# A change to a kernel

A Trainium2 kernel in raw Bass. Each change is traced through the code before it is run; then its result is given, and at the end why.

## The inputs

The reference program's inputs, by name, type and shape:

~~~text
dense_ctx: float32 [512, 16]
ids: int32 [512, 39]
tbl_0: float32 [125000, 16]
tbl_1: float32 [125000, 16]
tbl_2: float32 [125000, 16]
tbl_3: float32 [12500, 16]
tbl_4: float32 [12500, 16]
tbl_5: float32 [12500, 16]
tbl_6: float32 [125000, 16]
tbl_7: float32 [12500, 16]
tbl_8: float32 [125000, 16]
tbl_9: float32 [12500, 16]
tbl_10: float32 [1250, 16]
tbl_11: float32 [12500, 16]
tbl_12: float32 [125000, 16]
tbl_13: float32 [1000, 16]
tbl_14: float32 [12500, 16]
tbl_15: float32 [125000, 16]
tbl_16: float32 [12500, 16]
tbl_17: float32 [125000, 16]
tbl_18: float32 [125000, 16]
tbl_19: float32 [125000, 16]
tbl_20: float32 [125000, 16]
tbl_21: float32 [125000, 16]
tbl_22: float32 [125000, 16]
tbl_23: float32 [125000, 16]
tbl_24: float32 [1250, 16]
tbl_25: float32 [1000, 16]
tbl_26: float32 [1250, 16]
tbl_27: float32 [1000, 16]
tbl_28: float32 [1000, 16]
tbl_29: float32 [12500, 16]
tbl_30: float32 [12500, 16]
tbl_31: float32 [1000, 16]
tbl_32: float32 [1000, 16]
tbl_33: float32 [1000, 16]
tbl_34: float32 [1250, 16]
tbl_35: float32 [1000, 16]
tbl_36: float32 [1000, 16]
tbl_37: float32 [1000, 16]
tbl_38: float32 [12500, 16]
W_top1: float32 [400, 512]
b_top1: float32 [512]
W_top2: float32 [512, 256]
b_top2: float32 [256]
W_top3: float32 [256, 1]
L0_rec_W0: float32 [128, 1521]
L0_rec_b0: float32 [128]
L0_rec_W1: float32 [128, 4992]
L0_rec_b1: float32 [128]
L0_rec_W2: float32 [128, 4992]
L0_rec_b2: float32 [128]
~~~

## The kernel

This version passes the check below.

~~~python
from contextlib import ExitStack
import concourse.bass as bass
from concourse import mybir
B, F, D, H = 512, 39, 16, 128
P = 128
COLS = 512
TILES_PER_GROUP = COLS // P
GROUPS = B * D // COLS
TILES = GROUPS * TILES_PER_GROUP
GB = COLS // D
TB = P // D
QUARTERS = B // P
FD = F * D
J1 = F + 1
SHIFTS = F // 2 + 1
PER_BLOCK = P // F
BLOCKS = -(-SHIFTS // PER_BLOCK)
ROWS = [F * min(PER_BLOCK, SHIFTS - PER_BLOCK * b) for b in range(BLOCKS)]
PAIRS = PER_BLOCK * F
LO = 64
STACK = LO + F
UNITS = COLS // H
CHUNKS = -(-F // UNITS)
WIDTH = [min(UNITS, F - UNITS * c) for c in range(CHUNKS)]
T_BANKS = 5
ACT_CHUNKS = [0, 1, 3, 4, 6, 7, 9]
DVE_CHUNKS = [c for c in range(CHUNKS) if c not in ACT_CHUNKS]
NA, ND = len(ACT_CHUNKS), len(DVE_CHUNKS)
RED = 4
HR = H // RED
X0_COPIES = 5
W2_SLOT = 5
W2_LOADS = -(-F // W2_SLOT)
W2_SLOTS = 3
PIECES = [(0, 2), (2, 3), (3, 4)]
TOP1, TOP2 = 512, 256
M1, M2 = TOP1 // P, TOP2 // P
SEL_AT = [8 + 3 * b for b in range(BLOCKS)]
PAIR_AT = [11 + 3 * b for b in range(BLOCKS)]
def tower_program(nc, ids, tables, dense_t, pair_a, pair_b, w1, w2, b0, b1, b2,
                  top1, top_b1, top2, top_b2, top3, select, consts, out):
    f32, f32r, i32 = mybir.dt.float32, mybir.dt.float32r, mybir.dt.int32
    ALU = mybir.AluOpType
    ACT = mybir.ActivationFunctionType
    AX = mybir.AxisListType
    ctx = ExitStack()
    with ctx:
        def sb(name, shape, dt=f32):
            return ctx.enter_context(nc.sbuf_tensor(name, shape, dt))
        def pb(name, shape):
            return ctx.enter_context(nc.psum_tensor(name, shape, f32))
        def sem(name):
            return ctx.enter_context(nc.semaphore(name))
        idx = sb("idx", [P, QUARTERS * F], i32)
        emb = sb("emb", [P, 2, FD])
        emb_dram = nc.dram_tensor("emb_scratch", (B, FD), f32, kind="Internal").ap()
        rep = sb("rep", [PAIRS, COLS])
        raw = sb("raw", [STACK, COLS])
        stack = sb("stack", [STACK, COLS], f32r)
        x0t = sb("x0t", [P, TILES_PER_GROUP, J1])
        diag = sb("diag", [P, 2, TB, J1])
        pairs = sb("pairs", [PAIRS, 2, COLS])
        x1 = sb("x1", [P, COLS])
        x1_hi = sb("x1_hi", [P, COLS], f32r)
        x1_lo = sb("x1_lo", [P, COLS], f32r)
        prod = sb("prod", [P, 2, J1, H])
        x2 = sb("x2", [P, 2, H])
        G = sb("G", [P, J1, B])
        w1_hi = sb("w1_hi", [P, F * H], f32r)
        w1_lo = sb("w1_lo", [P, F * H], f32r)
        w2_ring = sb("w2_ring", [P, W2_SLOTS, W2_SLOT * H])
        w_pair = sb("w_pair", [PAIRS, BLOCKS, H])
        sel = sb("sel", [STACK, BLOCKS * PAIRS + J1], f32r)
        mask = sb("mask", [P, TB])
        z0 = sb("z0", [P, B])
        z2 = sb("z2", [P, B])
        dense = sb("dense", [D, B])
        bias = sb("bias", [P, 2 + M1 + M2])
        bias16 = sb("bias16", [P, 1])
        w3 = sb("w3", [P, M2])
        y = sb("y", [1, B])
        flat_g = G[:, :, :].rearrange("p j b -> p (j b)")
        w1_raw = flat_g[:, 0:F * H]
        at = F * H
        pair_a_raw = flat_g[0:PAIRS, at:at + BLOCKS * H]
        at += BLOCKS * H
        pair_b_raw = flat_g[0:PAIRS, at:at + BLOCKS * H]
        at += BLOCKS * H
        sel_raw = flat_g[0:STACK, at:at + BLOCKS * PAIRS + J1]
        flat_p = prod[:, :, :, :].rearrange("p a j h -> p (a j h)")
        wt1 = flat_p[:, 0:4 * TOP1].rearrange("p (c n) -> p c n", c=4)
        wt2 = flat_p[:, 4 * TOP1:4 * TOP1 + M1 * TOP2].rearrange("p (c n) -> p c n", c=M1)
        at = 4 * TOP1 + M1 * TOP2
        h1 = flat_p[:, at:at + M1 * B].rearrange("p (c n) -> p c n", c=M1)
        at += M1 * B
        h2 = flat_p[:, at:at + M2 * B].rearrange("p (c n) -> p c n", c=M2)
        t_bank = [pb(f"t_bank{i}", [P, COLS]) for i in range(T_BANKS)]
        sel_bank = pb("sel_bank", [P, COLS])
        x1_bank = pb("x1_bank", [P, COLS])
        small_bank = pb("small_bank", [P, COLS])
        g_psum = small_bank[:, 0:TB * J1].rearrange("p (b j) -> p b j", b=TB)
        x0t_psum = small_bank[:, TB * J1:TB * J1 + J1]
        ids_loaded = sem("ids_loaded")
        w_loaded = sem("w_loaded")
        small_loaded = sem("small_loaded")
        raw_zeroed = sem("raw_zeroed")
        ones_set = sem("ones_set")
        bias16_ready = sem("bias16_ready")
        gathered = [sem(f"gathered{q}") for q in range(QUARTERS)]
        emb_stored = [sem(f"emb_stored{q}") for q in range(QUARTERS)]
        w_split_hi = sem("w_split_hi")
        w_split_lo = sem("w_split_lo")
        sel_ready = sem("sel_ready")
        wpair_ready = sem("wpair_ready")
        x0_loaded = sem("x0_loaded")
        stack_hi = sem("stack_hi")
        stack_lo = sem("stack_lo")
        x0t_mm = sem("x0t_mm")
        x0t_ready = sem("x0t_ready")
        sel_mm = sem("sel_mm")
        pair_ready = sem("pair_ready")
        pair_mm = sem("pair_mm")
        x1_ready = sem("x1_ready")
        x1_hi_ready = sem("x1_hi_ready")
        x1_lo_ready = sem("x1_lo_ready")
        z0_ready = sem("z0_ready")
        t_mm = sem("t_mm")
        act_scaled = sem("act_scaled")
        dve_scaled = sem("dve_scaled")
        summed = sem("summed")
        diag_ready = sem("diag_ready")
        g_mm = sem("g_mm")
        g_copied = sem("g_copied")
        w2_loaded = [sem(f"w2_loaded{i}") for i in range(W2_SLOTS)]
        w2_used = sem("w2_used")
        z2_ready = sem("z2_ready")
        top_loaded = sem("top_loaded")
        top_mm = sem("top_mm")
        h_ready = sem("h_ready")
        y_ready = sem("y_ready")
        y_stored = sem("y_stored")
        block = ctx.enter_context(nc.Block())
        def scaled_before(t, c):
            tile, chunk = (t, c - T_BANKS) if c >= T_BANKS else (t - 1, c - T_BANKS + CHUNKS)
            if chunk in ACT_CHUNKS:
                return act_scaled, tile * NA + (ACT_CHUNKS.index(chunk) + 1)
            return dve_scaled, tile * ND + (DVE_CHUNKS.index(chunk) + 1)
        @block.sync
        def _(sp):
            sp.dma_start(idx[:, :].rearrange("p (q f) -> p q f", q=QUARTERS),
                         ids.rearrange("(q p) f -> p q f", p=P)).then_inc(ids_loaded, 16)
            sp.dma_start(sel_raw, select).then_inc(w_loaded, 16)
            sp.dma_start(pair_a_raw, pair_a).then_inc(w_loaded, 16)
            sp.dma_start(pair_b_raw, pair_b).then_inc(w_loaded, 16)
            sp.dma_start(w1_raw, w1).then_inc(w_loaded, 16)
            for slot in range(2):
                sp.dma_start(prod[:, slot, F, :], b1.to_broadcast([P, H])).then_inc(small_loaded, 16)
            sp.dma_start(mask[:, :], consts).then_inc(small_loaded, 16)
            sp.dma_start(bias[:, 0:1], b0).then_inc(small_loaded, 16)
            sp.dma_start(bias[:, 1:2], b2).then_inc(small_loaded, 16)
            sp.dma_start(bias[:, 2:2 + M1], top_b1).then_inc(small_loaded, 16)
            sp.dma_start(bias[:, 2 + M1:], top_b2).then_inc(small_loaded, 16)
            sp.dma_start(w3[:, :], top3).then_inc(small_loaded, 16)
            sp.dma_start(dense[:, :], dense_t).then_inc(small_loaded, 16)
            for i in range(W2_SLOTS):
                sp.dma_start(w2_ring[:, i, :], w2[:, i * W2_SLOT * H:(i + 1) * W2_SLOT * H]).then_inc(w2_loaded[i], 16)
            sp.wait_ge(raw_zeroed, 1)
            def load_x0(g):
                src = emb_dram[bass.ds(g * GB, GB), :].rearrange("b (f d) -> f b d", d=D)
                for dst, row in ((rep, 0), (rep, F), (rep, 2 * F), (raw, 0), (raw, LO)):
                    sp.dma_start(dst[row:row + F, :].rearrange("f (b d) -> f b d", d=D), src).then_inc(x0_loaded, 16)
            for q in range(QUARTERS):
                sp.wait_ge(emb_stored[q], 16)
                if q == 0:
                    load_x0(0)
                with sp.Fori(max(q * GROUPS // QUARTERS, 1), (q + 1) * GROUPS // QUARTERS) as g:
                    sp.wait_ge(pair_ready, g * BLOCKS)
                    sp.wait_ge(stack_lo, g)
                    load_x0(g)
            sp.wait_ge(summed, TILES * RED)
            for c in range(3):
                sp.dma_start(wt1[:, c, :], top1[c * P:(c + 1) * P, :]).then_inc(top_loaded, 16)
            sp.dma_start(wt1[0:D, 3, :], top1[3 * P:3 * P + D, :]).then_inc(top_loaded, 16)
            sp.dma_start(wt2, top2.rearrange("(c p) n -> p c n", p=P)).then_inc(top_loaded, 16)
            for i in range(W2_SLOTS, W2_LOADS):
                n = min(W2_SLOT, F - i * W2_SLOT)
                sp.wait_ge(w2_used, i - W2_SLOTS + 1)
                sp.dma_start(w2_ring[:, i % W2_SLOTS, 0:n * H],
                             w2[:, i * W2_SLOT * H:(i * W2_SLOT + n) * H]).then_inc(w2_loaded[i % W2_SLOTS], 16)
            sp.wait_ge(y_ready, 1)
            sp.dma_start(out.rearrange("b o -> o b"), y[:, :]).then_inc(y_stored, 16)
            sp.wait_ge(y_stored, 16)
        @block.gpsimd
        def _(pool):
            pool.memset(raw[:, :], 0.0).then_inc(raw_zeroed, 1)
            pool.memset(x0t[:, :, :], 1.0).then_inc(ones_set, 1)
            pool.wait_ge(ids_loaded, 16)
            def gather(q, f):
                if q >= 2 and f == 0:
                    pool.wait_ge(emb_stored[q - 2], 16)
                pool.indirect_dma_start(
                    out=emb[:, q % 2, f * D:(f + 1) * D], out_offset=None, in_=tables[f],
                    in_offset=bass.IndirectOffsetOnAxis(ap=idx[:, q * F + f:q * F + f + 1], axis=0),
                ).then_inc(gathered[q], 16)
            def store(q):
                pool.wait_ge(gathered[q], 16 * F)
                pool.dma_start(emb_dram[q * P:(q + 1) * P, :], emb[:, q % 2, :]).then_inc(emb_stored[q], 16)
            def diagonal(t, slot, first):
                pool.wait_ge(x0t_ready, t + 1)
                if not first:
                    pool.wait_ge(g_mm, t - 1)
                pool.tensor_tensor(
                    diag[:, slot % 2, :, :],
                    x0t[:, slot:slot + 1, :].to_broadcast([P, TB, J1]),
                    mask[:, :].unsqueeze(2).to_broadcast([P, TB, J1]), ALU.mult).then_inc(diag_ready, 1)
            for f in range(F):
                gather(0, f)
            store(0)
            pool.wait_ge(small_loaded, 16 * 9)
            per_quarter = TILES // QUARTERS
            share = -(-F // (per_quarter - 1))
            for q in range(QUARTERS - 1):
                for i in range(per_quarter):
                    for f in range(i * share, min((i + 1) * share, F)):
                        gather(q + 1, f)
                    if i * share < F <= (i + 1) * share:
                        store(q + 1)
                    t = q * per_quarter + i
                    diagonal(t, t % TILES_PER_GROUP, t < 2)
            with pool.Fori(GROUPS - GROUPS // QUARTERS, GROUPS) as g:
                for s in range(TILES_PER_GROUP):
                    diagonal(g * TILES_PER_GROUP + s, s, False)
        @block.tensor
        def _(pe):
            def select_pairs(g, b):
                if b == 0:
                    pe.wait_ge(stack_lo, g + 1)
                if not (b == 0 and isinstance(g, int) and g == 0):
                    pe.wait_ge(pair_ready, g * BLOCKS + b)
                pe.matmul(sel_bank[0:ROWS[b], :], sel[:, b * PAIRS:b * PAIRS + ROWS[b]], stack[:, :],
                          start=True, stop=True).then_inc(sel_mm, 1)
            def pair_product(g, b):
                pe.wait_ge(pair_ready, g * BLOCKS + (b + 1))
                if b == 0 and not (isinstance(g, int) and g == 0):
                    pe.wait_ge(x1_ready, g)
                pe.matmul(x1_bank[:, :], w_pair[0:ROWS[b], b, :], pairs[0:ROWS[b], b % 2, :],
                          start=b == 0, stop=b == BLOCKS - 1).then_inc(pair_mm, 1)
            def transpose_x0(g, s, copied=None):
                if s == 0:
                    pe.wait_ge(stack_lo, g + 1)
                if not (s == 0 and isinstance(g, int) and g == 0):
                    pe.wait_ge(x0t_ready, g * TILES_PER_GROUP + s)
                if copied is not None:
                    pe.wait_ge(g_copied, copied)
                pe.matmul(x0t_psum, stack[:, s * P:(s + 1) * P], sel[:, BLOCKS * PAIRS:],
                          start=True, stop=True).then_inc(x0t_mm, 1)
            def g_product(t, slot, transposed):
                pe.wait_ge(summed, (t + 1) * RED)
                pe.wait_ge(diag_ready, t + 1)
                pe.wait_ge(x0t_ready, transposed)
                if not (isinstance(t, int) and t == 0):
                    pe.wait_ge(g_copied, t)
                pe.matmul(small_bank[:, 0:TB * J1], x2[:, slot % 2, :],
                          diag[:, slot % 2, :, :].rearrange("p b j -> p (b j)"),
                          start=True, stop=True).then_inc(g_mm, 1)
            def t_chunk(t, s, c, first_tile):
                if not (first_tile and c < T_BANKS):
                    pe.wait_ge(*scaled_before(t, c))
                cols = slice(c * COLS, c * COLS + WIDTH[c] * H)
                acc = t_bank[c % T_BANKS][:, 0:WIDTH[c] * H]
                hi, lo = x1_hi[:, s * P:(s + 1) * P], x1_lo[:, s * P:(s + 1) * P]
                pe.matmul(acc, hi, w1_hi[:, cols], start=True, stop=False)
                pe.matmul(acc, hi, w1_lo[:, cols], start=False, stop=False)
                pe.matmul(acc, lo, w1_hi[:, cols], start=False, stop=True).then_inc(t_mm, 1)
            def group(g, first=False, last=False):
                for s in range(TILES_PER_GROUP):
                    t = g * TILES_PER_GROUP + s
                    piece = 0 if s < 2 else s - 1
                    pe.wait_ge(x1_lo_ready, g * len(PIECES) + (piece + 1))
                    for c in range(CHUNKS):
                        p = s * CHUNKS + c
                        t_chunk(t, s, c, first and s == 0)
                        if p == 2:
                            transpose_x0(g, TILES_PER_GROUP - 1, None if first else t - 2)
                        if c == 5 and not (first and s < 2):
                            ahead = 0 if last else max(s - 1, 0)
                            g_product(t - 2, s, (g + 1) * TILES_PER_GROUP + ahead)
                        if not last:
                            if c == 8 and s > 0:
                                transpose_x0(g + 1, s - 1, None if first and s < 2 else t - 1)
                            if p in SEL_AT:
                                select_pairs(g + 1, SEL_AT.index(p))
                            if p in PAIR_AT:
                                pair_product(g + 1, PAIR_AT.index(p))
            pe.wait_ge(sel_ready, 1)
            pe.wait_ge(wpair_ready, 1)
            for b in range(BLOCKS):
                select_pairs(0, b)
                if b < TILES_PER_GROUP - 1:
                    transpose_x0(0, b)
                if b > 0:
                    pair_product(0, b - 1)
            pair_product(0, BLOCKS - 1)
            pe.wait_ge(w_split_lo, 1)
            group(0, first=True)
            with pe.Fori(1, GROUPS - 1) as g:
                group(g)
            group(GROUPS - 1, last=True)
            g_product(TILES - 2, 0, TILES)
            g_product(TILES - 1, 1, TILES)
            pe.wait_ge(g_copied, TILES)
            for j in range(F):
                i, k = j // W2_SLOT, j % W2_SLOT
                if k == 0:
                    pe.wait_ge(w2_loaded[i % W2_SLOTS], 16 * (i // W2_SLOTS + 1))
                mm = pe.matmul(t_bank[0][:, :], w2_ring[:, i % W2_SLOTS, k * H:(k + 1) * H], G[:, j, :],
                               start=j == 0, stop=j == F - 1)
                if k == W2_SLOT - 1 or j == F - 1:
                    mm.then_inc(w2_used, 1)
            pe.wait_ge(top_loaded, 16 * 5)
            pe.wait_ge(z0_ready, GROUPS)
            feats = [z0[:, :], G[:, F, :], dense[:, :], z2[:, :]]
            weights = [(0, P), (1, P), (3, D), (2, P)]
            for m in range(M1):
                for n in range(3):
                    w, k = weights[n]
                    pe.matmul(t_bank[1 + m][:, :], wt1[0:k, w, m * P:(m + 1) * P], feats[n],
                              start=n == 0, stop=False)
            pe.wait_ge(z2_ready, 1)
            for m in range(M1):
                pe.matmul(t_bank[1 + m][:, :], wt1[:, 2, m * P:(m + 1) * P], feats[3],
                          start=False, stop=True).then_inc(top_mm, 1)
            for m in range(M2):
                for c in range(M1):
                    pe.wait_ge(h_ready, c + 1)
                    mm = pe.matmul((sel_bank, x1_bank)[m][:, :], wt2[:, c, m * P:(m + 1) * P], h1[:, c, :],
                                   start=c == 0, stop=c == M1 - 1)
                mm.then_inc(top_mm, 1)
            for m in range(M2):
                pe.wait_ge(h_ready, M1 + m + 1)
                mm = pe.matmul(small_bank[0:1, :], w3[:, m:m + 1], h2[:, m, :], start=m == 0, stop=m == M2 - 1)
            mm.then_inc(top_mm, 1)
        @block.scalar
        def _(act):
            def copy_x0t(g, s, first):
                t = g * TILES_PER_GROUP + s
                act.wait_ge(x0t_mm, t + 1)
                if not first:
                    prev = t - TILES_PER_GROUP
                    act.wait_ge(act_scaled, (prev + 1) * NA)
                    act.wait_ge(dve_scaled, (prev + 1) * ND)
                    act.wait_ge(diag_ready, prev + 1)
                act.activation(x0t[:, s, 0:F], x0t_psum[:, 0:F], ACT.Copy).then_inc(x0t_ready, 1)
            def split_x0_hi(g, first):
                act.wait_ge(x0_loaded, (g + 1) * (16 * X0_COPIES))
                if not first:
                    act.wait_ge(x0t_mm, g * TILES_PER_GROUP)
                    act.wait_ge(sel_mm, g * BLOCKS)
                act.activation(stack[:, :], raw[:, :], ACT.Copy).then_inc(stack_hi, 1)
            def bias_x1(g, first):
                act.wait_ge(pair_mm, (g + 1) * BLOCKS)
                if not first:
                    act.wait_ge(x1_lo_ready, g * len(PIECES))
                    act.wait_ge(z0_ready, g)
                act.activation(x1[:, :], x1_bank[:, :], ACT.Identity, bias=bias[:, 0:1]).then_inc(x1_ready, 1)
            def split_x1_hi(g, i, first):
                a, b = PIECES[i]
                act.wait_ge(x1_ready, g + 1)
                if not first:
                    act.wait_ge(t_mm, (g - 1) * (TILES_PER_GROUP * CHUNKS) + b * CHUNKS)
                act.activation(x1_hi[:, a * P:b * P], x1[:, a * P:b * P], ACT.Copy).then_inc(x1_hi_ready, 1)
            def copy_g(t, g, s):
                act.wait_ge(g_mm, t + 1)
                act.activation(G[:, :, bass.ds(g * GB + s * TB, TB)].rearrange("p j b -> p b j"),
                               g_psum, ACT.Copy).then_inc(g_copied, 1)
            def scale_chunk(t, s, c, first):
                act.wait_ge(t_mm, t * CHUNKS + (c + 1))
                if c == ACT_CHUNKS[0]:
                    act.wait_ge(x0t_ready, t + 1)
                    if not (first and s < 2):
                        act.wait_ge(summed, (t - 1) * RED)
                for u in range(WIDTH[c]):
                    j = c * UNITS + u
                    last = act.activation(prod[:, s % 2, j, :], t_bank[c % T_BANKS][:, u * H:(u + 1) * H],
                                          ACT.Copy, scale=x0t[:, s, j:j + 1])
                last.then_inc(act_scaled, 1)
            def group(g, first=False, last=False):
                for s in range(TILES_PER_GROUP):
                    t = g * TILES_PER_GROUP + s
                    for c in ACT_CHUNKS:
                        scale_chunk(t, s, c, first)
                        if s == 0 and c == 0:
                            split_x1_hi(g, 2, first)
                        if s == 0 and c == 3:
                            copy_x0t(g, TILES_PER_GROUP - 1, first)
                        if c == 6 and not (first and s < 2):
                            copy_g(t - 2, g if s >= 2 else g - 1, (s - 2) % TILES_PER_GROUP)
                        if not last:
                            if s == 0 and c == 4:
                                split_x0_hi(g + 1, False)
                            if s > 0 and c == 9:
                                copy_x0t(g + 1, s - 1, False)
                            if s == 3 and c == 0:
                                bias_x1(g + 1, False)
                                split_x1_hi(g + 1, 0, False)
                            if s == 3 and c == 1:
                                split_x1_hi(g + 1, 1, False)
            act.wait_ge(w_loaded, 16 * 4)
            act.activation(sel[:, :], sel_raw, ACT.Copy).then_inc(sel_ready, 1)
            act.activation(w1_hi[:, :], w1_raw, ACT.Copy).then_inc(w_split_hi, 1)
            act.wait_ge(ones_set, 1)
            act.wait_ge(small_loaded, 16 * 9)
            split_x0_hi(0, True)
            for s in range(TILES_PER_GROUP - 1):
                copy_x0t(0, s, True)
            bias_x1(0, True)
            split_x1_hi(0, 0, True)
            split_x1_hi(0, 1, True)
            group(0, first=True)
            with act.Fori(1, GROUPS - 1) as g:
                group(g)
            group(GROUPS - 1, last=True)
            copy_g(TILES - 2, GROUPS - 1, 2)
            copy_g(TILES - 1, GROUPS - 1, 3)
            act.wait_ge(bias16_ready, 1)
            act.wait_ge(w2_used, W2_LOADS)
            act.activation(z2[:, :], t_bank[0][:, :], ACT.Identity, bias=bias16[:, 0:1]).then_inc(z2_ready, 1)
            for m in range(M1):
                act.wait_ge(top_mm, m + 1)
                act.activation(h1[:, m, :], t_bank[1 + m][:, :], ACT.Relu, bias=bias[:, 2 + m:3 + m]).then_inc(h_ready, 1)
            for m in range(M2):
                act.wait_ge(top_mm, M1 + m + 1)
                act.activation(h2[:, m, :], (sel_bank, x1_bank)[m][:, :], ACT.Relu,
                               bias=bias[:, 2 + M1 + m:3 + M1 + m]).then_inc(h_ready, 1)
            act.wait_ge(top_mm, M1 + M2 + 1)
            act.activation(y[:, :], small_bank[0:1, :], ACT.Copy).then_inc(y_ready, 1)
        @block.vector
        def _(dve):
            def split_x0_lo(g):
                dve.wait_ge(stack_hi, g + 1)
                dve.tensor_tensor(stack[LO:STACK, :], raw[LO:STACK, :], stack[LO:STACK, :],
                                  ALU.subtract).then_inc(stack_lo, 1)
            def form_pairs(g, b, first):
                dve.wait_ge(sel_mm, g * BLOCKS + (b + 1))
                if not (first and b < 2):
                    dve.wait_ge(pair_mm, g * BLOCKS + max(b - 1, 0))
                dve.tensor_tensor(pairs[0:ROWS[b], b % 2, :], sel_bank[0:ROWS[b], :], rep[0:ROWS[b], :],
                                  ALU.mult).then_inc(pair_ready, 1)
            def split_x1_lo(g, i):
                a, b = PIECES[i]
                dve.wait_ge(x1_hi_ready, g * len(PIECES) + (i + 1))
                dve.tensor_tensor(x1_lo[:, a * P:b * P], x1[:, a * P:b * P], x1_hi[:, a * P:b * P],
                                  ALU.subtract).then_inc(x1_lo_ready, 1)
            def sum_z0(g):
                dve.wait_ge(x1_ready, g + 1)
                dve.tensor_reduce(z0[:, bass.ds(g * GB, GB)],
                                  x1[:, :].rearrange("p (b d) -> p b d", d=D), AX.X, ALU.add)\
                   .then_inc(z0_ready, 1)
            def scale_chunk(t, s, c, first):
                dve.wait_ge(t_mm, t * CHUNKS + (c + 1))
                if c == DVE_CHUNKS[0]:
                    dve.wait_ge(x0t_ready, t + 1)
                    if not (first and s < 2):
                        dve.wait_ge(summed, (t - 1) * RED)
                j, n = c * UNITS, WIDTH[c]
                dve.tensor_tensor(prod[:, s % 2, j:j + n, :],
                                  t_bank[c % T_BANKS][:, 0:n * H].rearrange("p (j h) -> p j h", h=H),
                                  x0t[:, s, j:j + n].unsqueeze(2).to_broadcast([P, n, H]),
                                  ALU.mult).then_inc(dve_scaled, 1)
            def sum_over_j(t, slot, i, first):
                if i == 0:
                    dve.wait_ge(act_scaled, (t + 1) * NA)
                    dve.wait_ge(dve_scaled, (t + 1) * ND)
                    if not first:
                        dve.wait_ge(g_mm, t - 1)
                h = slice(i * HR, (i + 1) * HR)
                dve.tensor_reduce(x2[:, slot % 2, h], prod[:, slot % 2, :, h].rearrange("p j h -> p h j"),
                                  AX.X, ALU.add).then_inc(summed, 1)
            def group(g, first=False, last=False):
                for s in range(TILES_PER_GROUP):
                    t = g * TILES_PER_GROUP + s
                    for c in range(CHUNKS):
                        p = s * CHUNKS + c
                        if c in DVE_CHUNKS:
                            scale_chunk(t, s, c, first)
                        if not last:
                            if p in SEL_AT:
                                form_pairs(g + 1, SEL_AT.index(p), False)
                            if p == 5:
                                split_x0_lo(g + 1)
                            if p == 32:
                                split_x1_lo(g + 1, 0)
                            if p == 33:
                                split_x1_lo(g + 1, 1)
                            if p == 35:
                                sum_z0(g + 1)
                        if p == 2:
                            split_x1_lo(g, 2)
                        if c in (3, 5, 6, 8) and not (first and s == 0):
                            sum_over_j(t - 1, s + 1, (3, 5, 6, 8).index(c), first and s < 3)
            dve.wait_ge(w_loaded, 16 * 4)
            dve.tensor_tensor(w_pair[:, :, :].rearrange("p c h -> p (c h)"), pair_a_raw, pair_b_raw,
                              ALU.add).then_inc(wpair_ready, 1)
            dve.wait_ge(w_split_hi, 1)
            dve.tensor_tensor(w1_lo[:, :], w1_raw, w1_hi[:, :], ALU.subtract).then_inc(w_split_lo, 1)
            dve.wait_ge(small_loaded, 16 * 9)
            dve.tensor_scalar(bias16[:, :], bias[:, 1:2], float(D), None, ALU.mult).then_inc(bias16_ready, 1)
            split_x0_lo(0)
            for b in range(BLOCKS):
                form_pairs(0, b, True)
            split_x1_lo(0, 0)
            split_x1_lo(0, 1)
            sum_z0(0)
            group(0, first=True)
            with dve.Fori(1, GROUPS - 1) as g:
                group(g)
            group(GROUPS - 1, last=True)
            for i in range(RED):
                sum_over_j(TILES - 1, 1, i, False)
def kernel(**inputs):
    import numpy as np
    import concourse.bacc as _bacc
    from concourse.bass_utils import run_bass_kernel_spmd as _run
    w0 = np.asarray(inputs["L0_rec_W0"]).reshape(H, F, F)
    zero = np.zeros((F, H), w0.dtype)
    def shifted(w, first):
        wide = np.concatenate([w, w], axis=1).reshape(F * 2 * F, H)
        rows = [wide[s:s + (F - 1) * (2 * F + 1) + 1:2 * F + 1] for s in range(SHIFTS)]
        if not first:
            rows[0] = zero
        rows += [zero] * (BLOCKS * PER_BLOCK - SHIFTS)
        return np.ascontiguousarray(np.stack(rows).reshape(BLOCKS, PAIRS, H).transpose(1, 0, 2)).reshape(PAIRS, BLOCKS * H)
    def by_k(w):
        return np.ascontiguousarray(np.asarray(w).reshape(H, F, H).transpose(2, 1, 0)).reshape(H, F * H)
    select = np.zeros((STACK, BLOCKS * PAIRS + J1), np.float32)
    for row in (0, LO):
        for s in range(SHIFTS):
            for j in range(F):
                select[row + (j + s) % F, s * F + j] = 1.0
        for j in range(F):
            select[row + j, BLOCKS * PAIRS + j] = 1.0
    same = np.zeros((P, TB), np.float32)
    for p in range(P):
        same[p, p // D] = 1.0
    arrays = {
        "ids": np.ascontiguousarray(inputs["ids"]),
        "dense_t": np.ascontiguousarray(np.asarray(inputs["dense_ctx"]).T),
        "pair_a": shifted(w0.transpose(1, 2, 0), True),
        "pair_b": shifted(w0.transpose(2, 1, 0), False),
        "w1": by_k(inputs["L0_rec_W1"]),
        "w2": by_k(inputs["L0_rec_W2"]),
        "b0": np.asarray(inputs["L0_rec_b0"]).reshape(H, 1),
        "b1": np.asarray(inputs["L0_rec_b1"]).reshape(1, H),
        "b2": np.asarray(inputs["L0_rec_b2"]).reshape(H, 1),
        "top1": np.ascontiguousarray(inputs["W_top1"]),
        "top_b1": np.ascontiguousarray(np.asarray(inputs["b_top1"]).reshape(M1, P).T),
        "top2": np.ascontiguousarray(inputs["W_top2"]),
        "top_b2": np.ascontiguousarray(np.asarray(inputs["b_top2"]).reshape(M2, P).T),
        "top3": np.ascontiguousarray(np.asarray(inputs["W_top3"]).reshape(M2, P).T),
        "select": select,
        "consts": same,
    }
    for f in range(F):
        arrays[f"tbl_{f}"] = np.ascontiguousarray(inputs[f"tbl_{f}"])
    nc = _bacc.Bacc("TRN2", target_bir_lowering=False, num_devices=1)
    aps = {n: nc.dram_tensor(f"in_{n}", a.shape, mybir.dt.from_np(a.dtype), kind="ExternalInput").ap()
           for n, a in arrays.items()}
    out = nc.dram_tensor("out_y", (B, 1), mybir.dt.float32, kind="ExternalOutput").ap()
    tables = [aps.pop(f"tbl_{f}") for f in range(F)]
    tower_program(nc, tables=tables, out=out, **aps)
    r = _run(nc, [{f"in_{n}": a for n, a in arrays.items()}], core_ids=[0])
    return r.results[0]["out_y"]
~~~

## The check

Each version is built for the chip and then run in the instruction-level simulator with its race detector on. The run must end, and the outputs must be finite and agree with the reference within bounds. A version can fail by a data race, a semaphore race, a deadlock, NaN or inf, wrong values, a read of memory that it has not written, or a refusal by the build. The simulator fills memory that was never written with NaN and refuses most reads of bytes that still belong to an earlier tile.

## Change 1, to the kernel above

~~~diff
--- before.py
+++ after.py
@@ -32,11 +32,13 @@
 W2_SLOT = 5
 W2_LOADS = -(-F // W2_SLOT)
 W2_SLOTS = 3
-PIECES = [(0, 2), (2, 3), (3, 4)]
+PIECES = [(0, 3), (3, 4)]
+FOLD = 8
 TOP1, TOP2 = 512, 256
 M1, M2 = TOP1 // P, TOP2 // P
-SEL_AT = [8 + 3 * b for b in range(BLOCKS)]
-PAIR_AT = [11 + 3 * b for b in range(BLOCKS)]
+SEL_AT = [6 + 4 * b for b in range(BLOCKS)]
+PAIR_AT = [9 + 4 * b for b in range(BLOCKS)]
+SUM_AT = (3, 4, 6, 7)
 def tower_program(nc, ids, tables, dense_t, pair_a, pair_b, w1, w2, b0, b1, b2,
                   top1, top_b1, top2, top_b2, top3, select, consts, out):
     f32, f32r, i32 = mybir.dt.float32, mybir.dt.float32r, mybir.dt.int32
@@ -99,7 +101,7 @@
         x1_bank = pb("x1_bank", [P, COLS])
         small_bank = pb("small_bank", [P, COLS])
         g_psum = small_bank[:, 0:TB * J1].rearrange("p (b j) -> p b j", b=TB)
-        x0t_psum = small_bank[:, TB * J1:TB * J1 + J1]
+        x0t_psum = t_bank[(CHUNKS - 1) % T_BANKS][:, WIDTH[-1] * H:WIDTH[-1] * H + J1]
         ids_loaded = sem("ids_loaded")
         w_loaded = sem("w_loaded")
         small_loaded = sem("small_loaded")
@@ -128,6 +130,7 @@
         act_scaled = sem("act_scaled")
         dve_scaled = sem("dve_scaled")
         summed = sem("summed")
+        folded = sem("folded")
         diag_ready = sem("diag_ready")
         g_mm = sem("g_mm")
         g_copied = sem("g_copied")
@@ -213,6 +216,12 @@
                     diag[:, slot % 2, :, :],
                     x0t[:, slot:slot + 1, :].to_broadcast([P, TB, J1]),
                     mask[:, :].unsqueeze(2).to_broadcast([P, TB, J1]), ALU.mult).then_inc(diag_ready, 1)
+            def fold(t, slot):
+                ends = 2 * FOLD // UNITS
+                pool.wait_ge(act_scaled, t * NA + sum(c < ends for c in ACT_CHUNKS))
+                pool.wait_ge(dve_scaled, t * ND + sum(c < ends for c in DVE_CHUNKS))
+                pool.tensor_tensor(prod[:, slot % 2, FOLD:2 * FOLD, :], prod[:, slot % 2, FOLD:2 * FOLD, :],
+                                   prod[:, slot % 2, 0:FOLD, :], ALU.add).then_inc(folded, 1)
             for f in range(F):
                 gather(0, f)
             store(0)
@@ -227,9 +236,11 @@
                         store(q + 1)
                     t = q * per_quarter + i
                     diagonal(t, t % TILES_PER_GROUP, t < 2)
+                    fold(t, t)
             with pool.Fori(GROUPS - GROUPS // QUARTERS, GROUPS) as g:
                 for s in range(TILES_PER_GROUP):
                     diagonal(g * TILES_PER_GROUP + s, s, False)
+                    fold(g * TILES_PER_GROUP + s, s)
         @block.tensor
         def _(pe):
             def select_pairs(g, b):
@@ -245,27 +256,24 @@
                     pe.wait_ge(x1_ready, g)
                 pe.matmul(x1_bank[:, :], w_pair[0:ROWS[b], b, :], pairs[0:ROWS[b], b % 2, :],
                           start=b == 0, stop=b == BLOCKS - 1).then_inc(pair_mm, 1)
-            def transpose_x0(g, s, copied=None):
-                if s == 0:
-                    pe.wait_ge(stack_lo, g + 1)
-                if not (s == 0 and isinstance(g, int) and g == 0):
-                    pe.wait_ge(x0t_ready, g * TILES_PER_GROUP + s)
-                if copied is not None:
-                    pe.wait_ge(g_copied, copied)
+            def transpose_x0(s):
                 pe.matmul(x0t_psum, stack[:, s * P:(s + 1) * P], sel[:, BLOCKS * PAIRS:],
                           start=True, stop=True).then_inc(x0t_mm, 1)
-            def g_product(t, slot, transposed):
+            def g_product(t, slot):
                 pe.wait_ge(summed, (t + 1) * RED)
                 pe.wait_ge(diag_ready, t + 1)
-                pe.wait_ge(x0t_ready, transposed)
                 if not (isinstance(t, int) and t == 0):
                     pe.wait_ge(g_copied, t)
                 pe.matmul(small_bank[:, 0:TB * J1], x2[:, slot % 2, :],
                           diag[:, slot % 2, :, :].rearrange("p b j -> p (b j)"),
                           start=True, stop=True).then_inc(g_mm, 1)
-            def t_chunk(t, s, c, first_tile):
+            def t_chunk(t, s, c, first_tile, last):
                 if not (first_tile and c < T_BANKS):
                     pe.wait_ge(*scaled_before(t, c))
+                if c == CHUNKS - 1 - T_BANKS and not first_tile:
+                    pe.wait_ge(x0t_ready, t + (TILES_PER_GROUP - 1) + (0 if last else 1))
+                if c == CHUNKS - 1 and not last:
+                    transpose_x0(s)
                 cols = slice(c * COLS, c * COLS + WIDTH[c] * H)
                 acc = t_bank[c % T_BANKS][:, 0:WIDTH[c] * H]
                 hi, lo = x1_hi[:, s * P:(s + 1) * P], x1_lo[:, s * P:(s + 1) * P]
@@ -275,19 +283,13 @@
             def group(g, first=False, last=False):
                 for s in range(TILES_PER_GROUP):
                     t = g * TILES_PER_GROUP + s
-                    piece = 0 if s < 2 else s - 1
-                    pe.wait_ge(x1_lo_ready, g * len(PIECES) + (piece + 1))
+                    pe.wait_ge(x1_lo_ready, g * len(PIECES) + (1 if s < 3 else 2))
                     for c in range(CHUNKS):
                         p = s * CHUNKS + c
-                        t_chunk(t, s, c, first and s == 0)
-                        if p == 2:
-                            transpose_x0(g, TILES_PER_GROUP - 1, None if first else t - 2)
+                        t_chunk(t, s, c, first and s == 0, last)
                         if c == 5 and not (first and s < 2):
-                            ahead = 0 if last else max(s - 1, 0)
-                            g_product(t - 2, s, (g + 1) * TILES_PER_GROUP + ahead)
+                            g_product(t - 2, s)
                         if not last:
-                            if c == 8 and s > 0:
-                                transpose_x0(g + 1, s - 1, None if first and s < 2 else t - 1)
                             if p in SEL_AT:
                                 select_pairs(g + 1, SEL_AT.index(p))
                             if p in PAIR_AT:
@@ -296,8 +298,10 @@
             pe.wait_ge(wpair_ready, 1)
             for b in range(BLOCKS):
                 select_pairs(0, b)
-                if b < TILES_PER_GROUP - 1:
-                    transpose_x0(0, b)
+                if b < TILES_PER_GROUP:
+                    if b > 0:
+                        pe.wait_ge(x0t_ready, b)
+                    transpose_x0(b)
                 if b > 0:
                     pair_product(0, b - 1)
             pair_product(0, BLOCKS - 1)
@@ -306,8 +310,8 @@
             with pe.Fori(1, GROUPS - 1) as g:
                 group(g)
             group(GROUPS - 1, last=True)
-            g_product(TILES - 2, 0, TILES)
-            g_product(TILES - 1, 1, TILES)
+            g_product(TILES - 2, 0)
+            g_product(TILES - 1, 1)
             pe.wait_ge(g_copied, TILES)
             for j in range(F):
                 i, k = j // W2_SLOT, j % W2_SLOT
@@ -390,32 +394,30 @@
                     for c in ACT_CHUNKS:
                         scale_chunk(t, s, c, first)
                         if s == 0 and c == 0:
-                            split_x1_hi(g, 2, first)
-                        if s == 0 and c == 3:
-                            copy_x0t(g, TILES_PER_GROUP - 1, first)
+                            split_x1_hi(g, 1, first)
+                        if c == 1:
+                            if s > 0 and not last:
+                                copy_x0t(g + 1, s - 1, False)
+                            if s == 0 and not first:
+                                copy_x0t(g, TILES_PER_GROUP - 1, False)
                         if c == 6 and not (first and s < 2):
                             copy_g(t - 2, g if s >= 2 else g - 1, (s - 2) % TILES_PER_GROUP)
                         if not last:
-                            if s == 0 and c == 4:
+                            if s == 0 and c == 1:
                                 split_x0_hi(g + 1, False)
-                            if s > 0 and c == 9:
-                                copy_x0t(g + 1, s - 1, False)
-                            if s == 3 and c == 0:
+                            if s == 3 and c == 4:
                                 bias_x1(g + 1, False)
                                 split_x1_hi(g + 1, 0, False)
-                            if s == 3 and c == 1:
-                                split_x1_hi(g + 1, 1, False)
             act.wait_ge(w_loaded, 16 * 4)
             act.activation(sel[:, :], sel_raw, ACT.Copy).then_inc(sel_ready, 1)
             act.activation(w1_hi[:, :], w1_raw, ACT.Copy).then_inc(w_split_hi, 1)
             act.wait_ge(ones_set, 1)
             act.wait_ge(small_loaded, 16 * 9)
             split_x0_hi(0, True)
-            for s in range(TILES_PER_GROUP - 1):
+            for s in range(TILES_PER_GROUP):
                 copy_x0t(0, s, True)
             bias_x1(0, True)
             split_x1_hi(0, 0, True)
-            split_x1_hi(0, 1, True)
             group(0, first=True)
             with act.Fori(1, GROUPS - 1) as g:
                 group(g)
@@ -471,10 +473,11 @@
                 if i == 0:
                     dve.wait_ge(act_scaled, (t + 1) * NA)
                     dve.wait_ge(dve_scaled, (t + 1) * ND)
+                    dve.wait_ge(folded, t + 1)
                     if not first:
                         dve.wait_ge(g_mm, t - 1)
                 h = slice(i * HR, (i + 1) * HR)
-                dve.tensor_reduce(x2[:, slot % 2, h], prod[:, slot % 2, :, h].rearrange("p j h -> p h j"),
+                dve.tensor_reduce(x2[:, slot % 2, h], prod[:, slot % 2, FOLD:, h].rearrange("p j h -> p h j"),
                                   AX.X, ALU.add).then_inc(summed, 1)
             def group(g, first=False, last=False):
                 for s in range(TILES_PER_GROUP):
@@ -486,18 +489,16 @@
                         if not last:
                             if p in SEL_AT:
                                 form_pairs(g + 1, SEL_AT.index(p), False)
-                            if p == 5:
+                            if p == 2:
                                 split_x0_lo(g + 1)
-                            if p == 32:
+                            if p == 37:
                                 split_x1_lo(g + 1, 0)
-                            if p == 33:
-                                split_x1_lo(g + 1, 1)
-                            if p == 35:
+                            if p == 39:
                                 sum_z0(g + 1)
                         if p == 2:
-                            split_x1_lo(g, 2)
-                        if c in (3, 5, 6, 8) and not (first and s == 0):
-                            sum_over_j(t - 1, s + 1, (3, 5, 6, 8).index(c), first and s < 3)
+                            split_x1_lo(g, 1)
+                        if c in SUM_AT and not (first and s == 0):
+                            sum_over_j(t - 1, s + 1, SUM_AT.index(c), first and s < 3)
             dve.wait_ge(w_loaded, 16 * 4)
             dve.tensor_tensor(w_pair[:, :, :].rearrange("p c h -> p (c h)"), pair_a_raw, pair_b_raw,
                               ALU.add).then_inc(wpair_ready, 1)
@@ -509,7 +510,6 @@
             for b in range(BLOCKS):
                 form_pairs(0, b, True)
             split_x1_lo(0, 0)
-            split_x1_lo(0, 1)
             sum_z0(0)
             group(0, first=True)
             with dve.Fori(1, GROUPS - 1) as g:
~~~

### Trace

1. Hunks in order.
 - `PIECES` becomes two pieces, (0,3) and (3,4); `FOLD = 8`; `SEL_AT` = 6,10,…,30; `PAIR_AT` = 9,13,…,33; `SUM_AT` = 3,4,6,7.
 - `x0t_psum` moves from `small_bank` to `t_bank[4][:, 384:424]`.
 - New semaphore `folded`; Pool `fold` adds `prod` rows 0:8 into rows 8:16, called after each `diagonal`.
 - `transpose_x0` loses all its waits; `g_product` loses its `x0t_ready` wait; `t_chunk` gets an `x0t_ready` wait at c==4 and the transpose at c==9.
 - PE `group` and its prologue are rearranged: four transposes come in the prologue.
 - ACT `group`: `split_x1_hi`, `copy_x0t`, `split_x0_hi` and `bias_x1` move.
 - DVE: `sum_over_j` waits `folded` and reduces `FOLD:`; the splits move to p = 2, 37 and 39.

2. Constants: CHUNKS=10, WIDTH[9]=3, J1=40, BLOCKS=7, GROUPS=16, TILES=64, NA=7, ND=3. Columns 384:424 lie inside the 512-column bank and beside chunk 9's 0:384. DVE chunks are 2, 5 and 8, in banks 2, 0 and 3, so bank 4 (chunks 4 and 9) is shared by PE and ACT only.

3. Fold. Rows 0:16 are chunks 0 to 3: ACT chunks 0, 1, 3 give `t * NA + 3`, and DVE chunk 2 gives `t * ND + 1`. Both waits match. The operands are SBUF tensors, legal for Pool, and the output equals the first input element for element. Could tile t+2 overwrite the slot during the fold? Both engines wait `summed, (t' - 1) * RED` with t'=t+2, and `sum_over_j(t)` first waits `folded, t + 1`. Rows 8:40 then hold all terms, with row 39 the preset bias. This closes.

4. Does Pool order block anything? `fold(t-1)` follows `diagonal(t-1)`, which waits `g_mm` ≥ t-2, that is `g_product(t-3)`, issued in tile t-1 at c==5. DVE asks for `folded` ≥ t only in tile t at c==3. For the gather, share=3, so `store(1)` comes at i=12 after `fold(11)` and before `diagonal(12)`. ACT needs group 4's rows in tile 12 at c==1; `fold(11)` needs only tile 11's early chunks. No cycle.

5. Stack. `split_x0_hi(g+1)` waits `x0t_mm` ≥ 4(g+1). The prologue plus groups 0 to g-1 issue exactly 4+4g transposes, so that count is reached. In group g the transpose at tile 0's c==9 has no `stack_lo` wait of its own, but `select_pairs(g+1, 0)` at p=6 waits `stack_lo, g + 2` earlier on the PE queue. The prologue's first transpose likewise follows `select_pairs(0,0)`.

6. x1 pieces. `bias_x1(g+1)` at tile 3, c==4 (p=34) follows PE's last pair product at p=33; it waits `x1_lo_ready` ≥ 2(g+1) and `z0_ready`. `split_x1_hi(g+1,0)` waits for three tiles' chunks, 40g+30. Piece 1 waits 40g of the following group, all four tiles. The `x1_lo` rewrite follows through `x1_hi_ready`. PE waits 2g+1 for s<3 and 2g+2 for s=3. Closed.

7. Pairs. `form_pairs` b=2 at p=14 needs pair product 0, issued at p=9; b=6 at p=30 needs product 4, at p=25. DVE and PE advance without a cycle.

8. Bank 4 between PE and ACT. Can `copy_x0t` read while chunk 9's matmuls write the same bank? The copy stands after `scale_chunk` for c==1 of the next tile, whose wait is `t_mm` ≥ 10t+2. That includes chunk 9 of tile t-1. In the prologue the copies precede `split_x1_hi(0,0)`, and PE waits `x1_lo_ready` before group 0. Closed on that side.

9. The next overwrite is chunk 4 of the following tile, columns 0:512. Its guard is `pe.wait_ge(x0t_ready, t + (TILES_PER_GROUP - 1) + (0 if last else 1))`. Copies by position: prologue 4; t=1 makes the fifth, and the guard asks 5; t=2 asks 6 and t=3 asks 7; t=4 (group 1, s=0, `copy_x0t(1,3)`) makes the eighth, and the guard asks 8. A middle trip, t=30, asks 34, and `copy_x0t(8,1)` is the 34th. These fit.

10. Last group, `last=True`, t=60. The transpose for tile 63 was written to bank 4 at tile 59, c==9. Its copy is `copy_x0t(g, TILES_PER_GROUP - 1, False)`, made by ACT in tile 60 at c==1, and it is number 64. The guard at t=60, c==4 asks only 60+3+0 = 63, already reached by `copy_x0t(15,2)` in tile 59. Is there another order? `scaled_before(60,4)` is chunk 9 of tile 59, count 420 of `act_scaled`; ACT reaches it before chunks 0 and 1 of tile 60 and so before the copy. PE's chunks 0 to 3 wait on chunks 5 to 8 of tile 59. `x1_lo_ready` ≥ 31 is older still, and the last group issues no selection or pair product. `g_product` comes after chunk 4 at c==5. In the other direction, ACT's copy waits `t_mm` ≥ 602 and `x0t_mm` ≥ 64, which do not cover chunk 4, count 605.

11. So PE's matmuls over columns 0:512 of bank 4 and ACT's read of 384:423 are ordered by nothing. They touch the same bytes of one bank, and the Trainium skill's PSUM page says the hardware neither arbitrates nor stalls there. PE is likely to overwrite the transpose before ACT reads it.

12. Remaining trips of the guard: t=61 asks 64, which is met. t=62 asks 65. Total increments of `x0t_ready`: 4 prologue, 3 in group 0, 4×14 in groups 1 to 14, 1 in the last, making 64. Value 65 never arrives, so PE would stop at tile 62, c==4. ACT would wait for chunk 4's `t_mm`, and the kernel could not end. The offset for `last` would have to follow s, not be one constant.

13. Weighing. Two faults come from the same line. The unordered access at tile 60 exists on every schedule, since no semaphore links the pair, and it is met two tiles before the certain stall at tile 62. With the race detector on, the data race should be reported first. If the detector looked only at coincidence in time, or reported after the run, the hang would show instead. Forecast: a data race on `t_bank[4]`, with deadlock as the runner-up.

Verdict before the run: it fails with a data race (chance of passing: 2 in 100).

### Result

The version failed with a data race.

~~~text
PsumBankConflict: PSUM bank conflict (core 0): Activation READ(t_bank4) and the earlier PE WRITE(t_bank4) both use PSUM bank 4, partitions 0-31, and nothing orders them: the earlier instruction is PE instruction #2161 and engine Activation is only synchronized with PE instructions through #2152.
Prior Instruction I-1674 :  PE Matmult out=[dt.float32@t_bank4_set:[[512, 128], [1, 512]]] in=[dt.float32r@w1_hi_set+2048:[[4992, 128], [1, 512]], dt.float32r@x1_lo_set:[[512, 128], [1, 128]]] start_tensor_calc=False stop_tensor_calc=True tile_size=(128, 128) tile_position=(0, 0)  update:S[t_mm]++1
Current Instruction I-2501 : ACT Activation wait:S[diag_ready]>=60 out=[dt.float32@x0t_set+120:[[160, 128], [1, 39]]] in=[dt.float32@t_bank4_set+384:[[512, 128], [1, 39]], 0, 1, 0] func=ActivationFunctionType.Copy  update:S[x0t_ready]++1
~~~

## Trying a fix

Steps 10 and 12 found this: `w1_hi_set+2048` with `x1_lo_set` is chunk 4 of tile 60, and `x0t_set+120` is slot 3's copy, waiting `diag_ready` >= 60. The last group's guard must ask 64 at tile 60 and no more than 64 at the later tiles: 63 is too early, 65 and 66 never come.

~~~diff
--- before.py
+++ after.py
@@ -272,5 +272,5 @@
                     pe.wait_ge(*scaled_before(t, c))
                 if c == CHUNKS - 1 - T_BANKS and not first_tile:
-                    pe.wait_ge(x0t_ready, t + (TILES_PER_GROUP - 1) + (0 if last else 1))
+                    pe.wait_ge(x0t_ready, TILES if last else t + TILES_PER_GROUP)
                 if c == CHUNKS - 1 and not last:
                     transpose_x0(s)
~~~

Tile 60's chunk 4 now follows copy number 64, and tiles 61 to 63 ask that same reachable total. Earlier groups keep their counts. The new wait closes no cycle: the copy needs `t_mm` 602, `x0t_mm` 64 and `diag_ready` 60, and `diagonal(59)` needs `g_product(57)`, issued in tile 59. What remains is a fault in the fold or the moved splits that the first report hid; the recount found none. Chance of passing: 90 in 100.

The patched version passed the check.

The pass confirms that the guard of 64 is reached and orders the last transpose's copy before chunk 4; no cycle shows, at tile 62 or elsewhere. It is a simulator result, since the patched version was not run on a chip. The patch cures the fault. PE gives up only the unsafe overlap in tile 60, and the fold, the pieces and the bank move stay. Only tile 60 needs the wait for 64: the last group issues no transpose, so at tiles 61 to 63 the wait is already met and guards nothing new.

## Why change 1 failed

The rule that decides is that two engines on one PSUM bank and the same 32-partition quadrant conflict when no semaphore orders them. It comes from the message, and the Trainium skill's PSUM page agrees.

In the passing kernel the transpose lay in `small_bank`, and `g_product` waited for 64 there in the last group.

A chip could be harmed: the skill states that colliding reads return wrong data, and chunk 4 can overwrite the unread transpose. Not run.

The trace in hindsight. Step 1 has a false detail: DVE runs `sum_z0`, not a split, at p = 39; the splits move to p = 2 and 37. Nothing later rests on it. Steps 9, 10 and 12 decided the case and hold. The message names step 10's pair. Step 12's second fault, 65 asked at t=62 against 64 increments in all, follows from the code, but the run stopped first, so it was not seen. The patched version lacks it, since `TILES` caps the wait at 64. Its pass is consistent with the closed checks on the fold, the pieces and the pairs, in the simulator only.

To carry over. When a PSUM result is moved into a bank that a loop reuses, recount the guard's semaphore target in the peeled last trip: it must cover the last pending copy and stay within the total number of increments.
